# A change to a kernel

A Trainium2 kernel in raw Bass for eight cores. Each change is traced through the code before it is run; then its result is given, and at the end why.

## The inputs

From the reference program:

~~~python
kernel_name = 'mk_adaln_attn_ffn_d1_seqx_r8_4dcc5e'
~~~

The reference program's inputs, by name, type and shape, before any split over the cores:

~~~text
x: float32 [2, 512, 128]
cond_1024: float32 [2, 128]
L0_cond_Wx: float32 [128, 512]
L0_cond_Wh: float32 [128, 512]
L0_cond_b: float32 [512]
L0_attn_W_qkv: float32 [128, 384]
L0_attn_b_qkv: float32 [384]
L0_attn_ln_w: float32 [128]
L0_attn_ln_b: float32 [128]
L0_cond2_W_z: float32 [128, 128]
L0_cond2_U_z: float32 [128, 128]
L0_cond2_C_z: float32 [128, 128]
L0_cond2_b_z: float32 [128]
L0_cond2_W_r: float32 [128, 128]
L0_cond2_U_r: float32 [128, 128]
L0_cond2_C_r: float32 [128, 128]
L0_cond2_b_r: float32 [128]
L0_cond2_W: float32 [128, 128]
L0_cond2_U: float32 [128, 128]
L0_cond2_C: float32 [128, 128]
L0_cond2_b: float32 [128]
L0_ffn_gate: float32 [128, 8]
L0_ffn_W1: float32 [8, 128, 256]
L0_ffn_b1: float32 [8, 256]
L0_ffn_W2: float32 [8, 256, 128]
L0_ffn_b2: float32 [8, 128]
~~~

## The kernel

This version passes the check below. Parts that the changes do not touch are left out, as marked.

~~~python
from contextlib import ExitStack
import numpy as np
import concourse.bass as bass
from concourse import mybir
F32 = mybir.dt.float32
BF16 = mybir.dt.bfloat16
F16 = mybir.dt.float16
I32 = mybir.dt.int32
ALU = mybir.AluOpType
ACT = mybir.ActivationFunctionType
AX = mybir.AxisListType
CORES = 8
B, T, D = 2, 512, 128
QUARTERS = CORES // B
CH = T // QUARTERS
NCH = T // CH
# ... lines 17 to 20 left out
LN_EPS = 1e-5
NE, HID = 8, 256
KH = HID // 128
PARTS = 3
LSTM_ROUGH, LSTM_SWEEPS = 6, 13
GRU_ROUGH, GRU_SWEEPS = 8, 16
# ... lines 27 to 34 left out
def recurrent_kernel(nc: bass.Bass, t_in, out: bass.AP):
    with ExitStack() as ctx:
        def sb(name, shape, dt=F32):
            return ctx.enter_context(nc.sbuf_tensor(name, shape, dt))
        def sem(name):
            return ctx.enter_context(nc.semaphore(name))
# ... lines 41 to 45 left out
        BROWS = 96
        wx_x = sb("wx_x", [128, 4 * D + T])
        wx, xT = wx_x[:, 0:4 * D], wx_x[:, 4 * D:4 * D + T]
# ... lines 49 to 53 left out
        lnw, lnb = small[:, LNW:LNW + 1], small[:, LNB:LNB + 1]
        gate_w = small[:, GATE:GATE + NE]
        unit_rows = small[:, BIAS:BIAS + D]
        own_at = sb("own_at", [1, 1], I32)
# ... lines 58 to 62 left out
        qkv, gu, gc, gx = (rest[:, n * 3 * D:(n + 1) * 3 * D] for n in range(4))
        wv = sb("wv", [128, D])
        gu_neg = sb("gu_neg", [128, 3 * D], BF16)
        u_neg = sb("u_neg", [128, D])
# ... lines 67 to 72 left out
        bias_parts = sb("bias_parts", [BROWS, D], BF16)
        bias_all = sb("bias_all", [BROWS, D])
        NBIAS, GRU_BIAS, QKV_BIAS = 10, 4, 7
        gate_rows = sb("gate_rows", [BROWS, NBIAS])
        pick_gate = sb("pick_gate", [BROWS, NBIAS, CH], BF16)
# ... lines 78 to 82 left out
        neg_half = sb("neg_half", [128, NCH])
        mask = sb("mask", [128, WIDE])
        v_mean = sb("v_mean", [128, 2])
        x_lnb = sb("x_lnb", [128, T])
# ... lines 87 to 100 left out
        g_rz16 = sb("g_rz16", [128, NCH, 3, CH], F16)
        g_keep16 = g_rz16[:, :, 2, :]
        g_cand16 = sb("g_cand16", [128, NCH, CH], F16)
        g_new16 = sb("g_new16", [128, NCH, CH], F16)
        l_d = [sb(f"l_d{p}", [128, T + 1], BF16) for p in range(2)]
# ... lines 106 to 112 left out
        g_d = [sb(f"g_d{p}", [128, T + 1 + p * CH], BF16) for p in range(2)]
        own_change = g_d[1][:, T + 1:T + 1 + CH]
        g_all_d = sb("g_all_d", [128, NCH, CH], F16)
        g_rz = sb("g_rz", [128, NCH, 2, CH])
        g_keep = sb("g_keep", [128, NCH, CH])
        g_rh = [sb(f"g_rh{p}", [128, NCH, CH]) for p in range(2)]
        g_cand = sb("g_cand", [128, NCH, CH])
# ... lines 120 to 123 left out
        square_sum = sb("square_sum", [128, NCH])
        var_eps = sb("var_eps", [128, NCH])
        rstd = sb("rstd", [128, NCH])
        normed = sb("normed", [128, NCH, D])
        x2T = sb("x2T", [128, T])
# ... lines 129 to 135 left out
        shares = sb("shares", [128, NE])
        top = sb("top", [128, 8])
        struck = sb("struck", [128, NE])
        gates = sb("gates", [128, NE])
        gates_T = sb("gates_T", [NE, 128])
# ... lines 141 to 147 stand in the diff
        ps = ctx.enter_context(nc.psum_tensor("ps", [128, 8, 512], F32))
        G_BANK = NCH
        def l_pre(j, g, n=1):
            return ps[:, j, g * CH:(g + n) * CH]
        def g_pre(j, g):
            return ps[:, j, 0:CH] if g == 0 else ps[:, G_BANK + j, 2 * (g - 1) * CH:(2 * g - 1) * CH]
# ... lines 154 to 161 left out
        def attn(j, lo, n=CH, rows=128):
            return ps[0:rows, j, lo:lo + n]
        cond_rows_pre = ps[0:BROWS, G_BANK + NCH - 1, 0:D]
        GAP_BANK, GAP_UNITS = 5, 4
        UNIT_AT = [(GAP_BANK, u) for u in range(GAP_UNITS)] + [(bank, at) for bank in range(4) for at in (1, 2, 3)]
        UNIT_GROUPS = [(0, 4), (4, 7), (7, 10), (10, 13), (13, 16)]
        def units_pre(lo, hi):
            bank, at = UNIT_AT[lo]
            return ps[:, bank, at * CH:(at + hi - lo) * CH]
        ROWS_AT = [(6, 0), (7, 0), (0, 0), (1, 0), (5, 0), (2, 0), (3, 0), (6, 1)]
        GROUPS_FOR_ROWS = [1, 1, 2, 3, 3, 4, 5, 5]
        def expert_rows(e):
            bank, at = ROWS_AT[e]
            return ps[:, bank, at * D:(at + 1) * D]
        logits, fixed_rows, most_row = ps[:, 4, 3 * D:3 * D + NE], ps[:, 4, 2 * D:3 * D], ps[0:1, 7, D:2 * D]
        gates_T_pre = ps[0:NE, GAP_BANK, D:2 * D]
        wx16_ready, x16_ready, x16_neg_ready = sem("wx16_ready"), sem("x16_ready"), sem("x16_neg_ready")
        first_in, x_in, wh_in, small_in = sem("first_in"), sem("x_in"), sem("wh_in"), sem("small_in")
# ... lines 180 to 185 stand in the diff
        stage_sems = []
        def stage_sem(name):
            stage_sems.append(sem(name))
            return stage_sems[-1]
        qkv_pre, qkv_ready = stage_sem("qkv_pre"), stage_sem("qkv_ready")
        s_pre, s_ready, o_pre = stage_sem("s_pre"), stage_sem("s_ready"), stage_sem("o_pre")
        sq_ready, var_ready, rstd_ready = stage_sem("sq_ready"), stage_sem("var_ready"), stage_sem("rstd_ready")
        norm_step_dve, norm_step, normT_pre, x2_ready = stage_sem("norm_step_dve"), stage_sem("norm_step"), stage_sem("normT_pre"), stage_sem("x2_ready")
# ... lines 194 to 200 left out
        fixed_rows_pre, own_consts, w1_cast = stage_sem("fixed_rows_pre"), sem("own_consts"), sem("w1_cast")
        stored = stage_sem("stored")
        GATE_STEPS = 6
        moved_ready, most_pre, settled_step = stage_sem("moved_ready"), stage_sem("most_pre"), stage_sem("settled_step")
        sweep_sems = []
        def sweep_sem(name):
            sweep_sems.append(sem(name))
# ... lines 208 to 210 left out
        l_h_ready, l_d_ready, l_guess_ready = sweep_sem("l_h_ready"), sweep_sem("l_d_ready"), sweep_sem("l_guess_ready")
        g_r_pre, g_z_pre, g_keep_ready = sweep_sem("g_r_pre"), sweep_sem("g_z_pre"), sweep_sem("g_keep_ready")
        g_r_ready, g_z_ready = sweep_sem("g_r_ready"), sweep_sem("g_z_ready")
        g_rh_ready, g_cand_pre, g_cand_ready = sweep_sem("g_rh_ready"), sweep_sem("g_cand_pre"), sweep_sem("g_cand_ready")
        g_new_ready, g_h_ready, g_d_ready = sweep_sem("g_new_ready"), sweep_sem("g_h_ready"), sweep_sem("g_d_ready")
        g_guess_ready = sweep_sem("g_guess_ready")
        l_all_d_ready, g_all_d_ready = sweep_sem("l_all_d_ready"), sweep_sem("g_all_d_ready")
        arrived, go = sem("arrived"), [sem("go0"), sem("go1")]
        block = ctx.enter_context(nc.Block())
        def wait(eng, s, count):
            if count > 0:
                eng.wait_ge(s, count)
        def both_at_once(k, rough):
            return TWO_GATES_FROM <= k < rough
        def kept(eng, s, k0, rough):
            k = k0 + s // NCH
            if both_at_once(k, rough):
                eng.wait_ge(g_z_ready, s + 1)
            else:
                eng.wait_ge(g_keep_ready, s + 1 - ((rough - TWO_GATES_FROM) * NCH if rough and k >= rough else 0))
        def nth(s, k0, first):
            return s + 1 - max(0, first - k0) * NCH
# ... lines 233 to 254 left out
        def general_path(eng, stages, skip=None, before=None):
# ... lines 256 to 262 left out
                if skip:
                    branch.branch_hint(skip)
            with nc.body(redo, valid_engines=[eng.engine]):
                stages()
                eng.br(done)
# ... lines 268 to 274 stand in the diff
            def load(dst, src, s):
                sp.dma_start(dst, src).then_inc(s, 16)
            load(wx_x[:, 0:FIRST_COLS], t_in["wx_x"][:, 0:FIRST_COLS], first_in)
            load(wx_x[:, FIRST_COLS:], t_in["wx_x"][:, FIRST_COLS:], x_in)
            sp.wait_ge(first_in, 16)
            load(wh[:, :], t_in["Wh"], wh_in)
            sp.wait_ge(wh_in, 16)
            load(rest[:, :], t_in["rest"], rest_in)
            sp.wait_ge(rest_in, 16)
            w1_in = t_in["W1"].rearrange("e d (k h) -> d e k h", k=KH)
            w2_in = t_in["W2"].rearrange("e (k p) d -> p e k d", p=128)
            for n in range(FFN_PIECES):
                part = slice(n * NE // FFN_PIECES, (n + 1) * NE // FFN_PIECES)
# ... lines 288 to 309 left out
        def _(pool):
# ... lines 311 to 315 left out
            for x in l_d + g_d + g_rough + [l_h, g_h]:
# ... lines 317 to 321 left out
            pool.memset(neg_half[:, :], -0.5)
# ... lines 323 to 333 left out
                pool.wait_ge(pool_step, n[0])
            pool.wait_ge(small_in, 16)
            for g in range(3):
                at = cond_rows[:, g, GRU_BIAS + g:BROWS:BROWS // PARTS]
                link(pool.tensor_scalar(at, at, cond, None, ALU.add))
# ... lines 339 to 349 stand in the diff
                full_sweeps(pool, lambda k, n: None, L_PEELED, lambda side: barrier(pool, side))
                barrier(pool, 0)
                inv_deviation()
                barrier(pool, 1)
                full_sweeps(pool, lambda k, n: None, G_PEELED, lambda side: barrier(pool, side))
            general_path(pool, stages)
        @block.scalar
        def _(act):
            act.dma_start(small[:, :], t_in["small"]).then_inc(small_in, 16)
            def lstm(k0, n, rough=0, beside={}):
                for s in range(n + LAG):
                    k, j = k0 + s // NCH, s % NCH
                    if s in beside:
                        beside[s]()
                    ifo, cell = (l_ifo16, l_g16) if k < rough else (l_ifo, l_g)
                    if s < n:
                        act.wait_ge(l_pre_ready, s + 1)
                        act.activation(cell[:, j, :], l_pre(j, 3), ACT.Tanh).then_inc(l_g_ready, 1)
                    if s >= LAG:
                        before, i = k0 + (s - LAG) // NCH, (s - LAG) % NCH
                        tc = l_tc16 if before < rough else l_tc
                        act.wait_ge(l_c_ready, s - LAG + 1)
                        act.activation(tc[:, i, :], l_c[:, i * CH:(i + 1) * CH], ACT.Tanh).then_inc(l_tc_ready, 1)
                    if s < n:
                        act.activation(ifo[:, j, :, :].rearrange("p g t -> p (g t)"), l_pre(j, 0, 3),
                                       ACT.Sigmoid).then_inc(l_ifo_ready, 1)
# ... lines 376 to 378 left out
                               ACT.Copy).then_inc(qkv_ready, 1)
            def attention(first=0, beside=None):
                def square(j):
                    act.wait_ge(o_pre, j + 1)
                    wait(act, sq_ready, j)
# ... lines 384 to 412 stand in the diff
                        act.activation(rz[:, j, 0, :], g_pre(j, 0), ACT.Sigmoid).then_inc(g_r_ready, 1)
                        act.wait_ge(g_z_pre, s + 1)
                        if both_at_once(k, rough):
                            act.activation(g_rz16[:, j, 1:3, :].rearrange("p g t -> p (g t)"), g_both_updates(j),
                                           ACT.Sigmoid).then_inc(g_z_ready, 1)
                        else:
                            act.activation(rz[:, j, 1, :], g_pre(j, 1), ACT.Sigmoid).then_inc(g_z_ready, 1)
                            act.activation(keep[:, j, :], g_pre(j, 1), ACT.Sigmoid, scale=-1.0).then_inc(g_keep_ready, 1)
                    if s in beside:
                        beside[s]()
            def experts(at, steps=0):
                def units(group):
                    lo, hi = UNIT_GROUPS[group]
                    act.wait_ge(hid_pre, group + 1)
                    act.activation(hidden[:, lo:hi, :].rearrange("p u t -> p (u t)"), units_pre(lo, hi),
                                   ACT.Relu).then_inc(hid_ready, 1)
                wait(act, g_h_ready, steps)
                act.activation(h_own[:, :], g_h[:, bass.ds(at + 1, CH)], ACT.Copy).then_inc(h_own_ready, 1)
# ... lines 431 to 433 left out
                act.activation(shares[:, :], shifted[:, :], ACT.Sigmoid, bias=first_lead[:, 0:1],
                               scale=2.0).then_inc(shares_ready, 1)
# ... lines 436 to 440 left out
            def own_x2(at):
                act.wait_ge(x2_ready, NCH)
                act.activation(x2_own[:, :], x2T[:, bass.ds(at, CH)], ACT.Copy).then_inc(x2_own_ready, 1)
            def guarded_base():
                act.wait_ge(base_ready, 1)
                act.activation(base_guard[:, :], h_base[:, :], ACT.Copy, scale=GUARD).then_inc(base_guard_ready, 1)
            def w1_rounded(i):
                def step():
                    if i == 0:
                        act.wait_ge(ffn_in, 16 * (FFN_LOADS + 1))
                    act.activation(w1_guard[:, i, :], w1[:, i, :], ACT.Copy, scale=1.0 / GUARD).then_inc(w1_cast, 1)
# ... lines 452 to 458 left out
            def input_negative():
                act.wait_ge(rest_in, 16)
                act.activation(gx_neg[:, :], gx[:, D:2 * D], ACT.Copy, scale=-1.0).then_inc(neg_ready, 1)
            def pick_negative():
                act.wait_ge(gates_picked, 1)
                act.activation(pick_neg[:, :], pick_gate[:, GRU_BIAS + 1, :], ACT.Copy, scale=-1.0).then_inc(neg_ready, 1)
# ... lines 465 to 467 left out
            def own_offset():
# ... lines 469 to 471 left out
            at, = offset
# ... lines 473 to 476 left out
            def stages():
# ... lines 478 to 483 left out
                full_sweeps(act, gru, G_PEELED, lambda side: barrier(act, side))
# ... lines 485 to 487 left out
        def _(dve):
# ... lines 489 to 503 left out
            dve.tensor_copy(x16[:, 0:CH], xT[:, 0:CH]).then_inc(x16_ready, 1)
            dve.tensor_copy(wx16[:, 2 * D:4 * D], wx[:, 2 * D:4 * D]).then_inc(wx16_ready, 1)
            dve.wait_ge(x_in, 16)
            dve.tensor_copy(x16[:, CH:T], xT[:, CH:T]).then_inc(x16_ready, 1)
            dve.wait_ge(x16_ready, 2)
            dve.tensor_scalar(x16_neg[:, :], x16[:, :], -1.0, None, ALU.mult).then_inc(x16_neg_ready, 1)
            dve.wait_ge(small_in, 16)
            dve.tensor_copy(cond16[:, :], cond).then_inc(prep_step, 1)
            dve.tensor_copy(bias_parts[:, :], bias).then_inc(prep_step, 1)
            dve.wait_ge(prep_step, 2)
            dve.tensor_tensor(bias_rest[:, :], bias, bias_parts[:, :], ALU.subtract).then_inc(prep_step, 1)
            def lstm(k0, n, rough=0, beside={}):
                for s in range(n + LAG):
# ... lines 517 to 519 left out
                    if s >= LAG:
                        dve.wait_ge(l_tc_ready, s - LAG + 1)
                        if before < rough:
                            state = l_rough[before % 3][:, i * CH + 2:(i + 1) * CH + 2]
                            dve.tensor_tensor(state, l_ifo16[:, i, 2, :], l_tc16[:, i, :], ALU.mult).then_inc(l_h_ready, 1)
                        else:
                            state = l_h[:, i * CH + 1:(i + 1) * CH + 1]
                            dve.tensor_tensor(state, l_ifo[:, i, 2, :], l_tc[:, i, :], ALU.mult).then_inc(l_h_ready, 1)
                    if s < n:
                        dve.wait_ge(l_ifo_ready, s + 1)
                        dve.wait_ge(l_g_ready, s + 1)
                        dve.tensor_tensor(ig[:, j, :], ifo[:, j, 0, :], cell[:, j, :], ALU.mult).then_inc(l_ig_ready, 1)
                    if s >= LAG and before >= rough:
                        change = l_d[before % 2][:, i * CH + 1:(i + 1) * CH + 1]
                        dve.wait_ge(l_h_ready, s - LAG + 1)
                        if before:
                            dve.wait_ge(l_guess_ready, nth(s - LAG, k0, max(1, rough)))
                            dve.tensor_tensor(change, state, l_guess(i), ALU.subtract).then_inc(l_d_ready, 1)
                        else:
                            dve.tensor_copy(change, state).then_inc(l_d_ready, 1)
# ... lines 540 to 545 left out
                    if s < n:
                        dve.wait_ge(l_ig_ready, s + 1)
                        if j:
                            wait(dve, l_c_ready, s)
                        dve.tensor_tensor_scan(l_c[:, j * CH:(j + 1) * CH], ifo[:, j, 1, :], ig[:, j, :],
                                               l_c[:, j * CH - 1:j * CH] if j else 0.0, ALU.mult,
                                               ALU.add).then_inc(l_c_ready, 1)
            def prep(ins):
                ins.then_inc(prep_step, 1)
            def bias_second():
                dve.wait_ge(prep_step, BIAS_REST)
                prep(dve.tensor_copy(bias_parts[0:64, :], bias_rest[0:64, :]))
            def bias_third():
                dve.wait_ge(prep_step, BIAS_REST + 1)
# ... lines 560 to 563 left out
            def wh_negative():
                dve.wait_ge(prep_step, WH_PART0)
                prep(dve.tensor_scalar(wh_neg[:, :], wh_parts[:, 0, :], -1.0, None, ALU.mult))
            HALVES = [slice(0, 2 * D), slice(2 * D, 4 * D)]
            def wh_left(half):
                def step():
                    at = HALVES[half]
                    prep(dve.tensor_tensor(wh_rest[:, at], wh[:, at], wh_parts[:, 0, at], ALU.subtract))
                return step
            def wh_second():
                dve.wait_ge(prep_step, WH_REST)
                prep(dve.tensor_copy(wh_parts[:, 1, :], wh_rest[:, :]))
            def wh_third(half):
                def step():
                    at = HALVES[half]
                    dve.wait_ge(prep_step, WH_PART1)
                    prep(dve.tensor_tensor(wh_parts[:, 2, at], wh_rest[:, at], wh_parts[:, 1, at], ALU.subtract))
                return step
            def value_sum():
                dve.wait_ge(rest_in, 16)
# ... lines 584 to 586 left out
            def means():
                dve.wait_ge(prep_step, BIAS_SUM)
# ... lines 589 to 591 left out
            def centred():
                dve.wait_ge(prep_step, BIAS_MEAN)
                prep(dve.tensor_scalar(wv[:, :], qkv[:, 2 * D:3 * D], v_mean[:, 0:1], None, ALU.subtract))
            def all_biases():
                dve.wait_ge(cond_rows_sum, 1)
                prep(dve.scalar_tensor_tensor(out=bias_all[:, :], in0=bias, scalar=v_mean[0:BROWS, 1:2], in1=cond_rows_pre,
                                              op0=ALU.subtract, op1=ALU.add))
            def bias_step(n):
                def step():
                    dve.wait_ge(prep_step, BIAS_ALL + n)
                    if n == 0:
                        prep(dve.tensor_copy(bias_parts[:, :], bias_all[:, :]))
                    elif n == 1:
                        prep(dve.tensor_tensor(bias_rest[:, :], bias_all[:, :], bias_parts[:, :], ALU.subtract))
                    elif n == 2:
                        prep(dve.tensor_copy(bias_parts[0:64, :], bias_rest[0:64, :]))
                    else:
                        prep(dve.tensor_tensor(bias_parts[0:32, :], bias_rest[0:32, :], bias_parts[0:32, :], ALU.subtract))
                return step
            def gu_first():
                prep(dve.tensor_copy(gu_parts[:, 0, :], gu))
            def gu_negative():
                dve.wait_ge(prep_step, GU_PART0)
                prep(dve.tensor_scalar(gu_neg[:, :], gu_parts[:, 0, :], -1.0, None, ALU.mult))
            def gu_left():
                prep(dve.tensor_tensor(gu_rest[:, :], gu[:, 0:2 * D], gu_parts[:, 0, 0:2 * D], ALU.subtract))
            def gu_second():
                dve.wait_ge(prep_step, GU_REST)
                prep(dve.tensor_copy(gu_parts[:, 1, 0:2 * D], gu_rest[:, :]))
# ... lines 621 to 667 stand in the diff
                add_x(3)
            def own_state(at):
                dve.tensor_copy(h_base[:, :], g_h[:, bass.ds(at + 1, CH)]).then_inc(base_ready, 1)
            def gru(k0, n, rough=0, own_at=None, beside={}):
                def reset_state(s):
                    k, j = k0 + s // NCH, s % NCH
                    rz, states = (g_rz16 if k < rough else g_rz), (g_rough[(k - 1) % 3] if k <= rough else g_h)
                    rh = (g_rh16 if k < rough else g_rh)[k % 2]
                    dve.wait_ge(g_r_ready, s + 1)
                    dve.tensor_tensor(rh[:, j, :], rz[:, j, 0, :], states[:, j * CH:(j + 1) * CH],
                                      ALU.mult).then_inc(g_rh_ready, 1)
                def candidate_share(s):
                    k, j = k0 + s // NCH, s % NCH
                    rz, cand, new = (g_rz16, g_cand16, g_new16) if k < rough else (g_rz, g_cand, g_new)
                    dve.wait_ge(g_z_ready, s + 1)
                    dve.wait_ge(g_cand_ready, s + 1)
                    dve.tensor_tensor(new[:, j, :], rz[:, j, 1, :], cand[:, j, :], ALU.mult).then_inc(g_new_ready, 1)
                def new_state(s):
                    k, j = k0 + s // NCH, s % NCH
                    keep, new, h = (g_keep16, g_new16, g_rough[k % 3]) if k < rough else (g_keep, g_new, g_h)
                    kept(dve, s, k0, rough)
                    dve.wait_ge(g_new_ready, s + 1)
                    if j:
                        wait(dve, g_h_ready, s)
                    if rough and s == (BASE_SWEEP + 1) * NCH:
                        dve.wait_ge(base_ready, 1)
                    dve.tensor_tensor_scan(h[:, j * CH + 1:(j + 1) * CH + 1], keep[:, j, :], new[:, j, :],
                                           h[:, j * CH:j * CH + 1] if j else 0.0, ALU.mult, ALU.add).then_inc(g_h_ready, 1)
                def state_change(s):
                    k, j = k0 + s // NCH, s % NCH
                    at = slice(j * CH + 1, (j + 1) * CH + 1)
                    dve.wait_ge(g_h_ready, s + 1)
                    if k:
                        dve.wait_ge(g_guess_ready, nth(s, k0, max(1, rough)))
                        dve.tensor_tensor(g_d[k % 2][:, at], g_h[:, at], g_guess(j), ALU.subtract).then_inc(g_d_ready, 1)
                    else:
                        dve.tensor_copy(g_d[k % 2][:, at], g_h[:, at]).then_inc(g_d_ready, 1)
# ... lines 705 to 722 left out
                if rough:
                    dve.wait_ge(base_guard_ready, 1)
                    dve.wait_ge(g_h_ready, n)
                    dve.scalar_tensor_tensor(out=own_change, in0=g_h[:, bass.ds(own_at + 1, CH)], scalar=GUARD,
                                             in1=base_guard[:, :], op0=ALU.mult, op1=ALU.subtract).then_inc(own_change_ready, 1)
            def token_gates():
# ... lines 729 to 738 left out
                dve.scalar_tensor_tensor(out=gates[:, :], in0=struck[:, :], scalar=BELOW_LOGITS, in1=shares[:, :],
                                         op0=ALU.is_lt, op1=ALU.mult).then_inc(gate_step, 1)
                dve.wait_ge(gate_step, GATE_STEPS)
            def begin(e, total):
                dve.wait_ge(out_pre, e + 1)
                dve.tensor_scalar(total, expert_rows(e), gates[:, e:e + 1], None, ALU.mult).then_inc(sums_ready, 1)
            def add(e, total):
                dve.wait_ge(out_pre, e + 1)
                dve.scalar_tensor_tensor(out=total, in0=expert_rows(e), scalar=gates[:, e:e + 1], in1=total,
                                         op0=ALU.mult, op1=ALU.add).then_inc(sums_ready, 1)
            def weighted_sum(beside=((), (), ())):
                begin(0, sums[:, :])
                begin(1, sums_odd[:, :])
                for step in beside[0]:
                    step()
                dve.wait_ge(sums_ready, 1)
                add(2, sums[:, :])
                dve.wait_ge(sums_ready, 2)
                add(3, sums_odd[:, :])
                dve.wait_ge(fixed_rows_pre, 1)
                dve.wait_ge(sums_ready, 4)
                dve.tensor_tensor(sums_odd[:, :], fixed_rows, sums_odd[:, :], ALU.add).then_inc(sums_ready, 1)
                dve.wait_ge(sums_ready, 3)
                add(4, sums[:, :])
                for step in beside[1]:
                    step()
                dve.wait_ge(sums_ready, 5)
                add(5, sums_odd[:, :])
                for step in beside[2]:
                    step()
                dve.wait_ge(sums_ready, 6)
                add(6, sums[:, :])
                dve.wait_ge(sums_ready, 8)
                dve.tensor_tensor(sums[:, :], sums[:, :], sums_odd[:, :], ALU.add).then_inc(sums_ready, 1)
                dve.wait_ge(sums_ready, 9)
                add(NE - 1, sums[:, :])
# ... lines 775 to 786 stand in the diff
                    at = slice(j * CH + 1, (j + 1) * CH + 1)
                    dve.wait_ge(g_h_ready, GRU_SWEEPS * NCH)
                    dve.wait_ge(g_guess_ready, (GRU_SWEEPS - GRU_ROUGH) * NCH)
                    dve.tensor_tensor(g_d[(GRU_SWEEPS - 1) % 2][:, at], g_h[:, at], g_guess(j),
                                      ALU.subtract).then_inc(g_d_ready, 1)
# ... lines 792 to 800 stand in the diff
            def all_settled():
                dve.wait_ge(settled_step, 2)
                dve.tensor_scalar(settled[:, :], worst[:, :], SETTLED, None, ALU.is_le).then_inc(settled_step, 1)
            offset = []
            def own_offset():
# ... lines 806 to 815 stand in the diff
            weighted_sum([[early_gru_changes, most_moved], [worst_moved], [all_settled]])
            def stages():
                barrier(dve, 1)
                full_sweeps(dve, lstm, L_PEELED, lambda side: barrier(dve, side))
                barrier(dve, 0)
                attention()
                barrier(dve, 1)
                full_sweeps(dve, gru, G_PEELED, lambda side: barrier(dve, side))
                own_state(at)
# ... lines 825 to 828 left out
        def _(pe):
            def mm(out_, lhsT, rhs, start=False):
                return pe.matmul(out_, lhsT, rhs, start=start, stop=True, skip_group_check=True)
# ... lines 832 to 845 left out
            def exact_x(s):
                g, j = divmod(s, NCH)
                at, tokens = slice(g * D, (g + 1) * D), slice(j * CH, (j + 1) * CH)
# ... lines 849 to 855 left out
            def lstm(k0, n, rough=0):
                for s in range(n):
                    k, j = k0 + s // NCH, s % NCH
                    lo = j * CH
# ... lines 860 to 881 left out
                    elif k <= rough:
                        if s == NCH:
                            pe.wait_ge(l_g_ready, 1)
                            pe.wait_ge(l_ifo_ready, 1)
                            pe.wait_ge(prep_step, LSTM_BIAS)
                            gate_biases(0)
                            pe.wait_ge(prep_step, WH_PART0)
# ... lines 889 to 894 left out
                        if s in COND_AT:
                            gate = COND_AT.index(s)
                            if gate == 0:
                                pe.wait_ge(consts_ready, 1)
                                pe.wait_ge(cond_rows_ready, 1)
                                pe.wait_ge(rest_in, 16)
# ... lines 901 to 903 left out
                        for g in range(4):
                            if FIRST_EXACT_AT[g] == s:
                                pe.wait_ge(prep_step, WH_NEG)
# ... lines 907 to 910 left out
                        if s == rough * NCH:
                            pe.wait_ge(prep_step, WH_PART2)
# ... lines 913 to 922 left out
                        if k == rough:
                            if j == NCH - 1:
                                pe.wait_ge(prep_step, BIAS_ALL)
                            mm(l_guess(j), ident16[:, :], new[:, lo + 2:lo + 2 + CH], start=True).then_inc(l_guess_ready, 1)
                    else:
                        wait(pe, l_d_ready, nth(s - NCH, k0, rough))
                        d = l_d[(k - 1) % 2]
                        for g in range(4):
                            for part in range(1 if rough else PARTS):
                                ins = mm(l_pre(j, g), wh_parts[:, part, g * D:(g + 1) * D], d[:, lo:lo + CH])
                        if rough and k == LSTM_SWEEPS - 1:
# ... lines 934 to 938 left out
                        ins = mm(l_guess(j), ident16[:, :], d[:, lo + 1:lo + 1 + CH], start=(k == 1))
# ... lines 940 to 942 left out
            def keep_busy(count):
                for _ in range(count):
                    mm(ps[:, 0, :], warm_rhs[:, 0:128], warm_rhs[:, :], start=True)
            def gru_constants(j):
# ... lines 947 to 954 stand in the diff
                    states = l_h[:, 1 + j * CH:1 + (j + 1) * CH]
                    wait(pe, l_ifo_ready, last - (NCH - 1 - j))
                    wait(pe, l_g_ready, last - (NCH - 1 - j))
                    mm(attn(j, 0), bias_parts[:, :], pick_gate[:, QKV_BIAS, :], start=True)
                    mm(attn(j, CH), bias_parts[:, :], pick_gate[:, QKV_BIAS + 1, :])
                    mm(attn(j, 2 * CH), pick_gate[:, QKV_BIAS + 2, :], bias_parts[:, :])
                    wait(pe, l_h_ready, last - (NCH - 1 - j))
                    mm(attn(j, 0), qkv[:, 0:D], states)
                    mm(attn(j, CH), qkv[:, D:2 * D], states)
                    mm(attn(j, 2 * CH), states, wv[:, :]).then_inc(qkv_pre, 1)
                def scores(j):
                    pe.wait_ge(qkv_ready, j + 1)
                    ins = mm(attn(j, 0), qkv_chunks[:, j, 1, :], qkv_chunks[:, j, 0, :], start=True)
                    if j:
                        ins = mm(attn(j, CH, SPAN), qkv_chunks[:, j - 1, 1, :], qkv_chunks[:, j, 0, 0:SPAN])
                    ins.then_inc(s_pre, 1)
                def rows(j):
                    pe.wait_ge(s_ready, j + 1)
                    ins = mm(attn(j, 0, D), sT[:, j, 0:CH], qkv_chunks[:, j, 2, :], start=True)
                    if j:
# ... lines 975 to 998 stand in the diff
            def units_base(u):
                return mm(units_pre(u, u + 1), w1[:, u, :], h_base[:, :])
            IN_LOOP = range(GAP_UNITS, NE * KH)
            def units_early(s):
                u = s - (GRU_ROUGH * NCH + 1) + IN_LOOP[0]
                if u in IN_LOOP:
                    pe.wait_ge(g_r_ready, s + 1)
                    units_bias(u)
                u = s - ((BASE_SWEEP + 2) * NCH + 1) + IN_LOOP[0]
                if u in IN_LOOP:
                    if u == IN_LOOP[0]:
                        pe.wait_ge(base_ready, 1)
                        pe.wait_ge(ffn_in, 16 * (FFN_LOADS + 1))
                    pe.wait_ge(g_r_ready, s + 1)
                    units_base(u)
            def gru(k0, n, rough=0, early=NCH):
# ... lines 1015 to 1033 stand in the diff
                            if g == 1 and k == rough:
                                mm(g_guess(j), ident16[:, :], new[:, lo + 1:lo + 1 + CH]).then_inc(g_guess_ready, 1)
                            ins = rough_change(k, rough, g_pre(j, g), gu_parts, gu_neg, g, new[:, lo:lo + CH],
                                               old[:, lo:lo + CH] if k > 1 else None)
                            if g == 1 and both_at_once(k, rough):
                                ins = mm(g_neg_update(j), gu_neg[:, D:2 * D], new[:, lo:lo + CH])
                                if k > TWO_GATES_FROM:
                                    ins = mm(g_neg_update(j), gu_parts[:, 0, D:2 * D], old[:, lo:lo + CH])
                            ins.then_inc(gate_pre, 1)
                    elif s < n:
                        wait(pe, g_d_ready, nth(s - NCH, k0, rough))
                        d = g_d[(k - 1) % 2]
                        for g, gate_pre in enumerate((g_r_pre, g_z_pre)):
                            if g == 1:
                                mm(g_guess(j), ident16[:, :], d[:, lo + 1:lo + 1 + CH]).then_inc(g_guess_ready, 1)
                            for part in range(1 if rough else PARTS):
                                ins = mm(g_pre(j, g), gu_parts[:, part, g * D:(g + 1) * D], d[:, lo:lo + CH])
                            if rough and k == GRU_SWEEPS - 1:
                                pe.wait_ge(g_all_d_ready, j + 1)
                                for part in range(1, PARTS):
                                    ins = mm(g_pre(j, g), gu_parts[:, part, g * D:(g + 1) * D], g_all_d[:, j, :])
                            ins.then_inc(gate_pre, 1)
                    if s:
                        k, j = k0 + (s - 1) // NCH, (s - 1) % NCH
                        if k:
                            kept(pe, s - 1, k0, rough)
                            if 1 < k <= rough:
                                mm(g_pre(j, 2), gu_neg[:, 2 * D:3 * D], g_rh16[(k - 1) % 2][:, j, :])
                            elif k > 1:
                                mm(g_pre(j, 2), u_neg[:, :], g_rh[(k - 1) % 2][:, j, :])
                            pe.wait_ge(g_rh_ready, nth(s - 1, k0, 1))
                            if k < rough:
                                ins = mm(g_pre(j, 2), gu_parts[:, 0, 2 * D:3 * D], g_rh16[k % 2][:, j, :])
                            else:
                                ins = mm(g_pre(j, 2), gu[:, 2 * D:3 * D], g_rh[k % 2][:, j, :])
                            ins.then_inc(g_cand_pre, 1)
                    if rough and s < n:
                        units_early(s)
                    if rough and NCH <= s < 2 * NCH:
                        i = (s + 1) % NCH
                        pe.wait_ge(neg_ready, 2)
                        pe.wait_ge(g_cand_ready, s - 2)
# ... lines 1076 to 1080 left out
            def experts(steps=0, changes=0, beside=None):
                def last_reads(bank):
                    chunk = bank - NCH
                    pe.wait_ge(g_cand_ready, steps - (NCH - 1 - chunk))
# ... lines 1085 to 1101 left out
                def changed_units(group):
                    lo, hi = UNIT_GROUPS[group]
# ... lines 1104 to 1112 left out
                if steps:
                    pe.wait_ge(g_r_ready, steps)
                    for group in range(1, len(UNIT_GROUPS)):
                        changed_units(group)
                def expert(e):
                    pe.wait_ge(hid_ready, GROUPS_FOR_ROWS[e])
                    if e < 2:
                        wait(pe, g_d_ready, changes and changes - 1 + e)
# ... lines 1121 to 1144 left out
            pe.wait_ge(rest_in, 16)
# ... lines 1146 to 1149 left out
            def stages():
# ... lines 1151 to 1155 left out
                full_sweeps(pe, gru, G_PEELED, lambda side: barrier(pe, side))
                experts()
            general_path(pe, stages, skip)
def kernel(**inputs):
# ... lines 1160 to 1179 left out
    for core in range(CORES):
# ... lines 1181 to 1183 left out
        own_at = np.full((D, 1), q, np.float32)
# ... lines 1185 to 1197 left out
~~~

## The check

Each version is built for the chip and then run in the instruction-level simulator with its race detector on. The run must end, and the outputs must be finite and agree with the reference within bounds. A version can fail by a data race, a semaphore race, a deadlock, NaN or inf, wrong values, a read of memory that it has not written, or a refusal by the build. The simulator fills memory that was never written with NaN and refuses most reads of bytes that still belong to an earlier tile.

## Change 1, to the kernel above

~~~diff
--- before.py
+++ after.py
@@ -141,7 +141,7 @@
         hidden = sb("hidden", [128, NE * KH, CH])
         sums = sb("sums", [128, D])
         sums_odd = sb("sums_odd", [128, D])
-        moved = sb("moved", [128, NCH + 2])
+        moved = sb("moved", [128, 3])
         most = sb("most", [128, 1])
         worst = sb("worst", [1, 1])
         settled = sb("settled", [1, 1], I32)
@@ -180,6 +180,7 @@
         rest_in, ffn_in = sem("rest_in"), sem("ffn_in")
         cond_rows_ready, cond_rows_sum = sem("cond_rows_ready"), sem("cond_rows_sum")
         prep_step, neg_ready = sem("prep_step"), sem("neg_ready")
+        x_lnb_ready, u_neg_ready = sem("x_lnb_ready"), sem("u_neg_ready")
         warm_ready, warm_set = sem("warm_ready"), sem("warm_set")
         pool_step, consts_ready = sem("pool_step"), sem("consts_ready")
         setup_step, gates_picked = sem("setup_step"), sem("gates_picked")
@@ -268,7 +269,7 @@
             nc.switch_bb(done)
         BIAS_REST, LSTM_BIAS, WH_PART0, WH_NEG, WH_REST, WH_PART1, WH_PART2 = 3, 5, 6, 7, 9, 10, 12
         BIAS_SUM, BIAS_MEAN, WV, BIAS_ALL, BIAS_SPLIT = 14, 16, 17, 18, 22
-        GU_PART0, GU_NEG, X_LNB, GU_REST, GU_PART1, GU_PART2, U_NEG = 23, 24, 25, 26, 27, 28, 29
+        GU_PART0, GU_NEG, GU_REST, GU_PART1, GU_PART2 = 23, 24, 25, 26, 27
         @block.sync
         def _(sp):
             FFN_PIECES = FFN_LOADS // 2
@@ -339,11 +340,15 @@
             pool.drain().then_inc(cond_rows_ready, 1)
             pool.tensor_scalar(own_at[:, :], small[0:1, OWN_AT:OWN_AT + 1], float(CH), None, ALU.mult)
             pool.drain().then_inc(own_consts, 1)
+            pool.wait_ge(x_in, 16)
+            pool.tensor_scalar(x_lnb[:, :], xT, lnb, None, ALU.add).then_inc(x_lnb_ready, 1)
+            pool.wait_ge(rest_in, 16)
+            pool.tensor_scalar(u_neg[:, :], gu[:, 2 * D:3 * D], -1.0, None, ALU.mult).then_inc(u_neg_ready, 1)
             def inv_deviation():
-                for half in range(2):
-                    at = slice(half * NCH // 2, (half + 1) * NCH // 2)
-                    pool.wait_ge(var_ready, half + 1)
-                    pool.tensor_tensor(rstd[:, at], var_eps[:, at], neg_half[:, at], ALU.pow).then_inc(rstd_ready, 1)
+                for j in range(NCH):
+                    pool.wait_ge(var_ready, j + 1)
+                    pool.tensor_tensor(rstd[:, j:j + 1], var_eps[:, j:j + 1], neg_half[:, j:j + 1],
+                                       ALU.pow).then_inc(rstd_ready, 1)
             inv_deviation()
             def stages():
                 barrier(pool, 1)
@@ -384,29 +389,34 @@
                     act.activation(squares[:, :], attn(j, 0), ACT.Square,
                                    accum_out=square_sum[:, j:j + 1]).then_inc(sq_ready, 1)
                 def scale(j):
-                    act.wait_ge(rstd_ready, j // 2 + 1)
+                    act.wait_ge(rstd_ready, j + 1)
                     act.activation(normed[:, j, :], attn(j, 0), ACT.Copy, scale=rstd[:, j:j + 1]).then_inc(norm_step, 1)
                 for j in range(first, NCH):
                     take_qkv(j)
                 square(0)
                 square(1)
-                if beside:
-                    beside()
                 scale(0)
                 square(2)
                 square(3)
+                if beside:
+                    beside()
                 scale(2)
             def gru(k0, n, rough=0, beside={}):
                 for s in range(n + 2):
-                    if 0 <= s - 2 < n:
+                    if 0 <= s - 2 < n and k0 + (s - 2) // NCH:
                         k, i = k0 + (s - 2) // NCH, (s - 2) % NCH
                         cand = g_cand16 if k < rough else g_cand
-                        if k:
-                            act.wait_ge(g_cand_pre, nth(s - 2, k0, 1))
-                        else:
-                            act.wait_ge(g_z_pre, s - 1)
+                        act.wait_ge(g_cand_pre, nth(s - 2, k0, 1))
                         act.activation(cand[:, i, :], g_pre(i, 2), ACT.Tanh).then_inc(g_cand_ready, 1)
-                    if s < n:
+                    if s < n and k0 + s // NCH == 0:
+                        rz, keep, cand = (g_rz16, g_keep16, g_cand16) if rough else (g_rz, g_keep, g_cand)
+                        act.wait_ge(g_z_pre, s + 1)
+                        act.activation(rz[:, s, 1, :], g_pre(s, 1), ACT.Sigmoid).then_inc(g_z_ready, 1)
+                        act.activation(keep[:, s, :], g_pre(s, 1), ACT.Sigmoid, scale=-1.0).then_inc(g_keep_ready, 1)
+                        act.activation(cand[:, s, :], g_pre(s, 2), ACT.Tanh).then_inc(g_cand_ready, 1)
+                        act.wait_ge(g_r_pre, s + 1)
+                        act.activation(rz[:, s, 0, :], g_pre(s, 0), ACT.Sigmoid).then_inc(g_r_ready, 1)
+                    elif s < n:
                         k, j = k0 + s // NCH, s % NCH
                         rz, keep = (g_rz16, g_keep16) if k < rough else (g_rz, g_keep)
                         act.wait_ge(g_r_pre, s + 1)
@@ -621,47 +631,42 @@
             def gu_third():
                 dve.wait_ge(prep_step, GU_PART1)
                 prep(dve.tensor_tensor(gu_parts[:, 2, 0:2 * D], gu_rest[:, :], gu_parts[:, 1, 0:2 * D], ALU.subtract))
-            def u_negative():
-                prep(dve.tensor_scalar(u_neg[:, :], gu[:, 2 * D:3 * D], -1.0, None, ALU.mult))
-            def x_and_lnb():
-                dve.wait_ge(x_in, 16)
-                prep(dve.tensor_scalar(x_lnb[:, :], xT, lnb, None, ALU.add))
             PREPARE = {0: bias_second, 1: bias_third, 2: wh_rounded, 3: wh_negative, 4: wh_left(0), 5: wh_left(1),
                        7: wh_second, 9: wh_third(0), 11: wh_third(1), 13: value_sum, 14: bias_sum, 15: means, 17: centred,
                        22: all_biases, 23: bias_step(0), 24: bias_step(1), 25: bias_step(2), 26: bias_step(3)}
-            PREPARE_GRU = [gu_first, gu_negative, x_and_lnb], [gu_left, gu_second, gu_third, u_negative]
-            def attention(beside=((), (), ())):
+            PREPARE_GRU = {0: gu_left, 1: gu_second, 2: gu_third}
+            def attention(beside=((), ())):
                 def masked(j):
                     n = WIDE if j else CH
                     dve.wait_ge(s_pre, j + 1)
                     dve.tensor_tensor(sT[:, j, 0:n], attn(j, 0, n), mask[:, 0:n], ALU.mult).then_inc(s_ready, 1)
-                def variance(half):
-                    at = slice(half * NCH // 2, (half + 1) * NCH // 2)
-                    dve.wait_ge(sq_ready, (half + 1) * NCH // 2)
-                    dve.tensor_scalar(var_eps[:, at], square_sum[:, at], 1.0 / D, LN_EPS, ALU.mult, ALU.add).then_inc(var_ready, 1)
+                def variance(j):
+                    dve.wait_ge(sq_ready, j + 1)
+                    dve.tensor_scalar(var_eps[:, j:j + 1], square_sum[:, j:j + 1], 1.0 / D, LN_EPS, ALU.mult,
+                                      ALU.add).then_inc(var_ready, 1)
                 def scale(j):
-                    dve.wait_ge(rstd_ready, j // 2 + 1)
+                    dve.wait_ge(rstd_ready, j + 1)
                     dve.tensor_scalar(normed[:, j, :], attn(j, 0), rstd[:, j:j + 1], None, ALU.mult).then_inc(norm_step_dve, 1)
                 def add_x(j):
                     at = slice(j * CH, (j + 1) * CH)
                     dve.wait_ge(normT_pre, j + 1)
                     dve.scalar_tensor_tensor(out=x2T[:, at], in0=attn(j, 0), scalar=lnw, in1=x_lnb[:, at],
                                              op0=ALU.mult, op1=ALU.add).then_inc(x2_ready, 1)
+                masked(0)
                 for step in beside[0]:
                     step()
-                masked(0)
                 masked(1)
+                masked(2)
+                variance(0)
+                masked(3)
+                variance(1)
                 for step in beside[1]:
                     step()
-                variance(0)
-                masked(2)
-                masked(3)
-                for step in beside[2]:
-                    step()
                 scale(1)
-                variance(1)
-                dve.wait_ge(prep_step, X_LNB)
+                variance(2)
+                dve.wait_ge(x_lnb_ready, 1)
                 add_x(0)
+                variance(3)
                 add_x(1)
                 scale(3)
                 add_x(2)
@@ -775,12 +780,11 @@
             def largest_change(column, of):
                 dve.tensor_reduce(moved[:, column:column + 1], of, AX.X, ALU.max,
                                   apply_absolute_value=True).then_inc(moved_ready, 1)
-            def lstm_change(j):
-                def step():
-                    largest_change(j, l_d[(LSTM_SWEEPS - 1) % 2][:, j * CH + 1:(j + 1) * CH + 1])
-                return step
+            def lstm_changes():
+                dve.wait_ge(l_d_ready, (LSTM_SWEEPS - LSTM_ROUGH) * NCH)
+                largest_change(0, l_d[(LSTM_SWEEPS - 1) % 2][:, 1:])
             def most_moved():
-                dve.wait_ge(moved_ready, NCH + 2)
+                dve.wait_ge(moved_ready, 3)
                 dve.tensor_reduce(most[:, :], moved[:, :], AX.X, ALU.max).then_inc(settled_step, 1)
             def last_changes():
                 for j in (NCH - 2, NCH - 1):
@@ -792,9 +796,9 @@
             def late_gru_changes():
                 dve.wait_ge(g_d_ready, (GRU_SWEEPS - GRU_ROUGH) * NCH)
                 dve.wait_ge(own_change_ready, 1)
-                largest_change(NCH, g_d[(GRU_SWEEPS - 1) % 2][:, 2 * CH + 1:])
+                largest_change(1, g_d[(GRU_SWEEPS - 1) % 2][:, 2 * CH + 1:])
             def early_gru_changes():
-                largest_change(NCH + 1, g_d[(GRU_SWEEPS - 1) % 2][:, 1:2 * CH + 1])
+                largest_change(2, g_d[(GRU_SWEEPS - 1) % 2][:, 1:2 * CH + 1])
             def worst_moved():
                 dve.wait_ge(most_pre, 1)
                 dve.tensor_reduce(worst[:, :], most_row, AX.X, ALU.max).then_inc(settled_step, 1)
@@ -806,10 +810,10 @@
                 dve.wait_ge(own_consts, 1)
                 offset.append(dve.value_load(own_at[0:1, 0:1], min_val=0, max_val=T - CH))
             lstm(0, LSTM_SWEEPS * NCH, LSTM_ROUGH, PREPARE)
-            attention(PREPARE_GRU + ([own_offset],))
+            attention(([gu_first, gu_negative, lstm_changes], [own_offset]))
             at, = offset
             skip = dve.mark_branch_hint_location()
-            gru(0, GRU_SWEEPS * NCH, GRU_ROUGH, own_at=at, beside={j + 1: lstm_change(j) for j in range(NCH)})
+            gru(0, GRU_SWEEPS * NCH, GRU_ROUGH, own_at=at, beside=PREPARE_GRU)
             last_changes()
             late_gru_changes()
             token_gates()
@@ -947,8 +951,10 @@
                 for g in (1, 2):
                     mm(g_pre(j, g), bias_parts[:, :], pick_gate[:, GRU_BIAS + g, :], start=(g == 1))
             def normed_columns(j):
-                pe.wait_ge(norm_step_dve, (j + 1) // 2)
-                pe.wait_ge(norm_step, j // 2 + 1)
+                if j % 2:
+                    pe.wait_ge(norm_step_dve, j // 2 + 1)
+                else:
+                    pe.wait_ge(norm_step, j // 2 + 1)
                 pe.transpose(attn(j, 0), normed[:, j, :], ident[:, :]).then_inc(normT_pre, 1)
             def attention(last, last_change, columns):
                 def queries_keys_values(j):
@@ -975,24 +981,23 @@
                         ins = mm(attn(j, 0, D, SPAN), sT[:, j, CH:WIDE], qkv_chunks[:, j - 1, 2, :])
                     ins.then_inc(o_pre, 1)
                 pe.wait_ge(prep_step, BIAS_SPLIT)
-                for j in range(NCH - 1):
-                    queries_keys_values(j)
+                queries_keys_values(0)
+                queries_keys_values(1)
                 scores(0)
+                queries_keys_values(2)
+                queries_keys_values(3)
                 scores(1)
-                queries_keys_values(NCH - 1)
                 rows(0)
+                scores(2)
                 rows(1)
-                scores(2)
                 scores(3)
-                wait(pe, l_d_ready, last_change)
-                gru_constants(0)
-                gru_constants(1)
                 rows(2)
                 rows(3)
+                wait(pe, l_d_ready, last_change)
+                for j in range(NCH):
+                    gru_constants(j)
                 for j in range(columns):
                     normed_columns(j)
-                gru_constants(2)
-                gru_constants(3)
             EARLY = NCH // 2
             def units_bias(u, start=False):
                 mm(units_pre(u, u + 1), unit_rows, ident[:, BROWS + u:BROWS + u + 1].broadcast_to([128, CH]), start)
@@ -1015,20 +1020,23 @@
                 for s in range(n + 1):
                     k, j = k0 + s // NCH, s % NCH
                     lo = j * CH
-                    if s == 1 and k == 0:
-                        for i in range(early, NCH):
-                            normed_columns(i)
+                    if k == 0 and 1 <= s <= NCH - early:
+                        normed_columns(early + s - 1)
                     if s < n and k == 0:
                         pe.wait_ge(x2_ready, j + 1)
-                        mm(g_pre(j, 0), bias_parts[:, :], pick_gate[:, GRU_BIAS, :], start=True)
-                        mm(g_pre(j, 0), gx[:, 0:D], x2T[:, lo:lo + CH]).then_inc(g_r_pre, 1)
                         for g in (1, 2):
                             ins = mm(g_pre(j, g), gx[:, g * D:(g + 1) * D], x2T[:, lo:lo + CH])
                         ins.then_inc(g_z_pre, 1)
+                        mm(g_pre(j, 0), bias_parts[:, :], pick_gate[:, GRU_BIAS, :], start=True)
+                        mm(g_pre(j, 0), gx[:, 0:D], x2T[:, lo:lo + CH]).then_inc(g_r_pre, 1)
                     elif s < n and k <= rough:
                         if j == 0 and k in (1, rough):
-                            pe.wait_ge(prep_step, GU_NEG if k == 1 else U_NEG)
+                            pe.wait_ge(prep_step, GU_NEG if k == 1 else GU_PART2)
+                            if k == 1:
+                                pe.wait_ge(u_neg_ready, 1)
                         pe.wait_ge(g_h_ready, s + 1 - NCH)
+                        if k == 1:
+                            wait(pe, g_r_ready, s + 1 - NCH)
                         new, old = (g_rough[(k - n_before) % 3] for n_before in (1, 2))
                         for g, gate_pre in enumerate((g_r_pre, g_z_pre)):
                             if g == 1 and k == rough:
@@ -1042,6 +1050,8 @@
                             ins.then_inc(gate_pre, 1)
                     elif s < n:
                         wait(pe, g_d_ready, nth(s - NCH, k0, rough))
+                        if k == 1:
+                            wait(pe, g_r_ready, s + 1 - NCH)
                         d = g_d[(k - 1) % 2]
                         for g, gate_pre in enumerate((g_r_pre, g_z_pre)):
                             if g == 1:
~~~

### Trace

1. The diff, hunk by hunk.
- `moved` narrows from NCH + 2 = 6 columns to 3.
- New plain semaphores `x_lnb_ready` and `u_neg_ready`.
- The `prep_step` constants after 24 are renumbered; X_LNB and U_NEG go.
- Pool computes `x_lnb` and `u_neg`, and `inv_deviation` goes per chunk.
- Scalar: `scale` waits per chunk, `beside` moves; in sweep 0 of `gru` the order is z, keep, candidate, r.
- Vector: `PREPARE_GRU` is split, `attention` reordered, `variance` goes per chunk.
- One `lstm_changes` into column 0; columns 1 and 2 for the GRU.
- Tensor: `normed_columns` waits by parity, `attention` order changes, transposes spread over s, z before r at k = 0, new `g_r_ready` waits at k = 1.

2. `moved`: is each column written before `most_moved`? Writers: `largest_change(0, ...)`, `largest_change(1, ...)`, `largest_change(2, ...)`. Each increments `moved_ready` once, and `dve.wait_ge(moved_ready, 3)` precedes the reduce over exactly 3 columns. `moved_ready` is made by `stage_sem`, as before. Full.

3. `lstm_changes` waits l_d_ready >= (13-6)*4 = 28. The LSTM loop increments once per step with before >= rough: sweeps 6 to 12, 4 chunks, 28. The last sweep is 12, 12 % 2 = 0, the `l_d[0]` that is read; `[:, 1:]` is 512 columns of T + 1. The wait is on the engine's own increments, all issued earlier, so it ends.

4. `prep_step` numbering. PREPARE leaves 22 (BIAS_SPLIT). `gu_first` gives 23, `gu_negative` waits 23 and gives 24. In `gru`, `gu_left` gives 25, `gu_second` waits 25 and gives 26, `gu_third` waits 26 and gives 27. Constants match. `gu_left` reads `gu_parts[:, 0]` with no wait of its own, but `gu_negative` already waited for 23 on this queue. The reader of parts 1 and 2 waits `GU_PART2` at k == rough; k = 1 waits 24. The call site of `beside` in Vector's `gru` is left out, though the passing version used keys 1 to 4 there. Key 0 is new; whether s starts at 0 is in a left-out line, and the sibling loops start at 0.

5. Pool's new work. `x_lnb` reads xT (both loads?). `x_in` covers the columns from FIRST_COLS on; the first part is `first_in`. Does Pool order itself after `first_in`? The sync queue issues the `x_in` load directly after the first one, and DMA completion is not FIFO per the Trainium skill's DMA page. Vector copies `xT[:, 0:CH]` before waiting `x_in`, so some xT columns lie within FIRST_COLS, whose wait there would be `first_in`. Pool's printed lines between show no `first_in` wait directly. 

6. Correction to step 5's scope: which Pool lines could supply `first_in`? From `pool.wait_ge(pool_step, n[0])` to the new line the listing is gapless: that wait, `small_in`, the cond loop, two drains, the `own_at` op. None waits for `first_in`. Only setup blocks before that (311 to 333) are unseen. `rest_in`, whose load is issued after `sp.wait_ge(first_in, 16)`, would imply it, but Pool waits for it only after the `x_lnb` op. The removed `x_and_lnb` ran on Vector, which had copied `xT[:, 0:CH]` already. So the printed lines leave Pool's read of `xT[:, 0:CH]` against the first DMA's write ordered by nothing but queue order. On silicon, if both loads spread over all 16 engines, the strongly ordered semaphore write of the second covers the first's data. The skill's rule still is to wait on the first DMA's own semaphore, and a detector working only from each DMA's own semaphore would see no edge. This stays open.

7. `u_neg`: Pool waits `rest_in`, writes, increments; Tensor waits `u_neg_ready` 1 at k = 1 and first reads `u_neg` after rough sweeps. Closed.

8. Variance chain. Vector: masked 0, prep, masked 1, masked 2, variance(0), masked 3, variance(1), offset, scale(1), variance(2), add_x(0), variance(3), add_x(1), scale(3), add_x(2), add_x(3). Tensor: q0, q1, scores 0, q2, q3, scores 1, rows 0, scores 2, rows 1, scores 3, rows 2, rows 3, constants, transposes 0 and 1. masked(2) needs scores 2, which needs s_ready 1 and qkv_ready 3: available. variance(0) needs square(0), needs rows 0. variance(2) needs square(2) behind scale(0), which needs rstd_ready 1 from variance(0). add_x(0) needs the transpose of 0, behind rows 3, behind masked(3), already issued. No cycle.

9. Transposes 2 and 3: `1 <= s <= NCH - early` gives s = 1 and 2. s = 2: chunk 3 waits norm_step_dve 2, scale(3), which follows add_x(1), which needs transpose 1 only. x2_ready 3 follows the transpose of 2 at s = 1. With early = 4 the range is empty.

10. Banks under the transposes. Chunk 1 waits only `norm_step_dve` 1. Could Scalar's square(1) still read bank 1? scale(1) waits rstd_ready 2, from var_ready 2, from sq_ready 2. Chunk 3 likewise with 4. Chunk 2 waits norm_step 2, the second even scale.

11. Sweep 0 of `gru`. Tensor fills bank 4 + j (z, candidate), then bank j (r). Scalar reads z, keep, candidate after g_z_pre, then r after g_r_pre. At s = 4 Tensor waits g_h_ready 1, which covers z, keep and candidate reads, and the added g_r_ready 1 covers r in bank 0. s = 7 waits 4 and 4. Scalar at s = 4 and 5 skips candidates; s = 6 makes the fifth, matching g_cand_pre 1 and Tensor's `g_cand_ready, s - 2` = 5 at s = 7. At s = 4 that wait is 2, and chunk 1's candidate read is the last Scalar read of bank 5.

12. General path: rough = 0 uses `g_rz`, `g_keep`, `g_cand`; the plain semaphores keep their value of 1. The barrier's body is left out.

13. Weighing. Counts, banks and wait cycles all close. The one open place is Pool's read of the first 128 columns of `xT`, which arrive by the `first_in` load, behind a wait for `x_in` alone. The read lost its guard when it moved from Vector to Pool. Unless unseen setup lines wait for it, or the detector credits queue order, a data race is the forecast, at nearly even odds.

Verdict before the run: it fails with a data race (chance of passing: 47 in 100).

### Result

The version passed the check. It also gave the right result on a Trainium2 chip.

## Why change 1 passed

A near version failed with a data race:

~~~text
PsumBankConflict: PSUM bank conflict (core 0): PE WRITE(ps) and the earlier Activation READ(ps) both use PSUM bank 0, partitions 0-31, and nothing orders them: the earlier instruction is Activation instruction #175 and engine PE is only synchronized with Activation instructions through #174.
Prior Instruction I-589 : ACT Activation wait:S[g_r_pre]>=1 out=[dt.float16@g_rz16_set:[[1536, 128], [1, 128]]] in=[dt.float32@ps_set:[[4096, 128], [1, 128]], 0, 1, 0] func=ActivationFunctionType.Sigmoid  update:S[g_r_ready]++1
[cut]
~~~

From that version to this one:

~~~diff
--- before.py
+++ after.py
@@ -413,6 +413,6 @@
                         act.wait_ge(g_z_pre, s + 1)
                         act.activation(rz[:, s, 1, :], g_pre(s, 1), ACT.Sigmoid).then_inc(g_z_ready, 1)
+                        act.activation(keep[:, s, :], g_pre(s, 1), ACT.Sigmoid, scale=-1.0).then_inc(g_keep_ready, 1)
                         act.activation(cand[:, s, :], g_pre(s, 2), ACT.Tanh).then_inc(g_cand_ready, 1)
-                        act.activation(keep[:, s, :], g_pre(s, 1), ACT.Sigmoid, scale=-1.0).then_inc(g_keep_ready, 1)
                         act.wait_ge(g_r_pre, s + 1)
                         act.activation(rz[:, s, 0, :], g_pre(s, 0), ACT.Sigmoid).then_inc(g_r_ready, 1)
@@ -1036,4 +1036,6 @@
                                 pe.wait_ge(u_neg_ready, 1)
                         pe.wait_ge(g_h_ready, s + 1 - NCH)
+                        if k == 1:
+                            wait(pe, g_r_ready, s + 1 - NCH)
                         new, old = (g_rough[(k - n_before) % 3] for n_before in (1, 2))
                         for g, gate_pre in enumerate((g_r_pre, g_z_pre)):
@@ -1049,4 +1051,6 @@
                     elif s < n:
                         wait(pe, g_d_ready, nth(s - NCH, k0, rough))
+                        if k == 1:
+                            wait(pe, g_r_ready, s + 1 - NCH)
                         d = g_d[(k - 1) % 2]
                         for g, gate_pre in enumerate((g_r_pre, g_z_pre)):
~~~

The riskiest spot is PSUM bank j at the start of sweep 1. In sweep 0 Scalar now reads z, keep and candidate first and runs the r Sigmoid on `g_pre(s, 0)` last. At k == 1 Tensor overwrites that bank. `g_h_ready` certifies the new state, which depends on z, keep and candidate. In sweep 0 it does not depend on r, and for chunk 0 it says nothing about the last Sigmoid.

The near version had only `pe.wait_ge(g_h_ready, s + 1 - NCH)`. Its message names Activation #175, which waits for `g_r_pre` and updates `g_r_ready`, and says Tensor is synchronized only through #174. The writer's own line is cut; it is likely the first k == 1 write of `g_pre(0, 0)`, at s = 4. Here `wait(pe, g_r_ready, s + 1 - NCH)` asks for 1 to 4 at s = 4 to 7, one per chunk. The same wait in the `g_d_ready` branch emits nothing: the general path calls `gru` for one sweep at a time with n = NCH, so `s + 1 - NCH` is never above 0 there. The remaining difference, keep moved ahead of the candidate, leaves the r Sigmoid last and touches only bank 4 + j, so it cannot remove the reported conflict in bank 0. It makes `g_cand_ready` cover the keep read too, which step 11 relies on for bank 5.

The rule comes from the message and the PSUM page: two engines on one bank and quadrant need an order, reads included. Before the change r was read first in sweep 0, so the later z and keep signals on Scalar's strict FIFO queue covered it.

The trace in hindsight. Step 6 assumed how the checker works, and step 13 built the forecast on it. Step 6 said a semaphore detector "would see no edge" between the first load and Pool's read of `xT[:, 0:CH]`. How the checker treats two loads of one queue was assumed, not shown.

Step 6 already held an argument for the chip. Both loads are issued by `sp` in order, and both fill slices of `wx_x` with 128 partitions, which by the DMA page gives k = 16. Each engine's increment is a strongly ordered write that lands only after that engine's earlier writes. By that page, the full `x_in` count on the chip then covers the first load too, if both loads use the same engines. The order of packets in a ring does not give this: there a read or a write after an earlier write is not ordered, and nothing is ordered across engines. Step 5 cited "not FIFO per the Trainium skill's DMA page", and as a caution that holds. Which wait orders Pool's read after the first load, perhaps one in the lines left out, cannot be told from the message; the chip run gave the right result.

Step 11 did close the real risk, with the `g_r_ready` wait, yet step 13 did not weigh it as the deciding place. Its counts of 1 and 4 hold.

To carry over. When a PSUM read is moved to the end of its engine's sequence, check that the next writer's wait follows from that read itself, not only from results computed out of its neighbours. Before calling a read of loaded data unordered, look in the lines left out too for a wait that covers that load; the order of two loads on one queue is by itself no such wait, but by the DMA page a wait for the full count of the later load covers the earlier one too if both use the same engines.
